# A change to a kernel

A Trainium2 kernel in Tile for eight cores. Each change is traced through the code before it is run; then its result is given, and at the end why.

## The inputs

From the reference program:

~~~python
kernel_name = 'mk_sandwich_d1_jaxref_r8_333c8b'
~~~

The reference program's inputs, by name, type and shape, before any split over the cores:

~~~text
L0_attn_hidden_states: bfloat16 [2, 1024, 512]
L0_attn_Wq: bfloat16 [512, 4096]
L0_attn_Wk: bfloat16 [512, 1024]
L0_attn_Wv: bfloat16 [512, 1024]
L0_attn_Wo: bfloat16 [4096, 512]
L0_ffn_w1: bfloat16 [1376, 512]
L0_ffn_w2: bfloat16 [1376, 512]
L0_ffn_w3: bfloat16 [512, 1376]
~~~

## The kernel

This version passes the check below. Lines that stand in the diff are not repeated here, as marked.

~~~python
import math
import numpy as np
import ml_dtypes
from concourse import mybir, bass
from concourse.kernels.custom_comms.mesh import tile_mesh_allgather_device, tile_mesh_alltoall_device
F32 = mybir.dt.float32
BF = mybir.dt.bfloat16
FP16 = mybir.dt.float16
I16 = mybir.dt.int16
AF = mybir.ActivationFunctionType
OP = mybir.AluOpType
AX = mybir.AxisListType
GROUPS = [list(range(8))]
NT = 1024
CODE = [-1.0, -0.6961928009986877, -0.5250730514526367, -0.39491748809814453, -0.28444138169288635,
        -0.18477343022823334, -0.09105003625154495, 0.0, 0.07958029955625534, 0.16093020141124725,
        0.24611230194568634, 0.33791524171829224, 0.44070982933044434, 0.5626170039176941,
        0.7229568362236023, 1.0]
SCALE = 1.0 / math.sqrt(128.0)
EPS = 1e-5
def input_shard_spec():
    g = ("core_b", "hbm")
    all8 = ("core_a", "core_b", "hbm")
    return {
        "L0_attn_Wq": (None, g),
        "L0_attn_Wk": (None, g),
        "L0_attn_Wv": (None, g),
        "L0_attn_Wo": (g, None),
        "L0_ffn_w1": (all8, None),
        "L0_ffn_w2": (all8, None),
        "L0_ffn_w3": (all8, None),
    }
def _tables():
    bf = ml_dtypes.bfloat16
    half = np.arange(64, dtype=np.float32)
    inv = 1.0 / 10000.0 ** (2.0 * half / 128)
    fr = np.arange(NT, dtype=np.float32)[None, :] * np.concatenate([inv, inv])[:, None]
    cos = np.cos(fr)
    sin = np.sin(fr)
    sin[64:] *= -1.0
    cs = np.stack([cos, sin], axis=1).reshape(128, 2, 2, 512).transpose(0, 2, 1, 3).reshape(128, 2048)
    p = np.arange(128)[:, None]
    a = np.arange(64)[None, :]
# ... lines 44 to 62 stand in the diff
        v = t[:].bitcast(dt)[0:shape[0], 0:m]
        if len(shape) == 3:
            v = v.rearrange("p (a b) -> p a b", a=shape[1])
# ... lines 66 to 71 stand in the diff
    with (
        nc.allow_low_precision("bf16 operands"),
        tc.sbuf_pool(name="const", bufs=1) as cp,
        tc.sbuf_pool(name="big", bufs=1) as big,
        tc.sbuf_pool(name="w2", bufs=2) as w2,
        tc.sbuf_pool(name="w3", bufs=3) as w3,
        tc.psum_pool(name="ps", bufs=1) as ps,
    ):
        nc.scalar.preload_act_table_set("natural_log_exp_and_others")
        k.cp, k.big, k.w2, k.w3, k.ps = cp, big, w2, w3, ps
        setup(tc, k, ins, outs)
        run(tc, k, False)
        flag = nc.values_load(k.bad[0:1, 0:1], min_val=0, max_val=128)
        with tc.If(flag > 0):
            load_x(nc, k)
            run(tc, k, True)
def setup(tc, k, ins, outs):
    nc = tc.nc
    cp, big = k.cp, k.big
    k.out = outs[0][:, :, :]
    k.x = ins["L0_attn_hidden_states"][:, :, :]
    small, cs, bias = _tables()
    t_small = nc.inline_tensor(small, name="tabsmall")
    t_cs = nc.inline_tensor(cs, name="tabcs")
    k.t_bias = nc.inline_tensor(bias, name="tabbias")
    tab = cp.tile([128, 512], BF, name="tab")
    k.wkv = cp.tile([128, 4, 512], BF, name="wkv")
    k.wq = cp.tile([128, 4, 1024], BF, name="wq")
# ... lines 100 to 106 stand in the diff
    xv = k.x.rearrange("b (c p) d -> b c p d", p=128)
    wq = ins["L0_attn_Wq"][:, :].rearrange("(k p) n -> p k n", p=128)
    k.xsrc = xv[bass.ds(b, 1)]
    def ldx(c, n=1):
        nc.sync.dma_start(out=k.x0[c // 4][:, c % 4:c % 4 + n, :],
                          in_=xv[bass.ds(b, 1), c:c + n, :, :].rearrange("o c p d -> p (o c) d"))
    nc.scalar.dma_start(out=tab[:], in_=t_small[:, :])
    ldx(0)
    ldx(1)
    ldx(2, 2)
    nc.scalar.dma_start(out=k.wkv[:, :, 256:512], in_=ins["L0_attn_Wv"][:, :].rearrange("(k p) n -> p k n", p=128))
    nc.scalar.dma_start(out=k.wkv[:, :, 0:256], in_=ins["L0_attn_Wk"][:, :].rearrange("(k p) n -> p k n", p=128))
    tv = t_cs[:, :].rearrange("p (h t f) -> p h t f", h=2, t=2)
    nc.sync.dma_start(out=k.tcs[0][:], in_=tv[:, 0])
    nc.sync.dma_start(out=k.wq[:, :, 0:512], in_=wq[:, :, 0:512])
    ldx(4, 4)
    nc.sync.dma_start(out=k.wq[:, :, 512:1024], in_=wq[:, :, 512:1024])
# ... lines 124 to 149 stand in the diff
NFN = 88064
def nf4_load(tc, k, ins):
    nc = tc.nc
    q = k.n([128, NFW], BF)
    nc.gpsimd.memset(q[:, 2048:NFW], 0.0)
    f1 = ins["L0_ffn_w1"][:, :].flatten()
    f2 = ins["L0_ffn_w2"][:, :].flatten()
    f3 = ins["L0_ffn_w3"][:, :].flatten()
    nc.sync.dma_start(out=q[0:43, 0:2048], in_=f1.rearrange("(p f) -> p f", f=2048))
    nc.sync.dma_start(out=q[43:86, 0:2048], in_=f2.rearrange("(p f) -> p f", f=2048))
    nc.sync.dma_start(out=q[86:128, 0:2048], in_=f3[0:42 * 2048].rearrange("(p f) -> p f", f=2048))
    nc.sync.dma_start(out=q[0:32, 2048:NFW], in_=f3[42 * 2048:NFN].rearrange("(p f) -> p f", f=64))
    return q
def nf4_steps(tc, k):
    nc = tc.nc
    big, w2 = k.big, k.w2
    W, N, NB = NFW, NFN, 33
    q = k.nq
    q3 = q.rearrange("p (b s) -> p b s", s=64)
    am = big.tile([128, NB], F32, name="nfam")
    nc.vector.tensor_reduce(out=am[:], in_=q3, axis=AX.X, op=OP.max, apply_absolute_value=True)
    yield
    rec = big.tile([128, NB], F32, name="nfrec")
    nc.vector.scalar_tensor_tensor(out=rec[:], in0=am[:], scalar=0.0, in1=am[:], op0=OP.is_equal, op1=OP.add)
    nc.vector.reciprocal(rec[:], rec[:])
    nc.vector.tensor_scalar(rec[:], rec[:], 32000.0, None, OP.mult)
    n16 = k.n([128, W], I16)
    nc.vector.tensor_tensor(out=n16.rearrange("p (b s) -> p b s", s=64), in0=q3,
                            in1=rec[:].unsqueeze(2).to_broadcast([128, NB, 64]), op=OP.mult)
    yield
    c16 = [float(np.float16(c)) for c in CODE]
    acc = k.n([128, W], FP16)
    first = True
    for i in range(1, 16):
        bound = float((np.float32(CODE[i - 1]) + np.float32(CODE[i])) * np.float32(0.5)) * 32000.0
        if i >= 8:
            op, d = OP.is_gt, c16[i] - c16[i - 1]
        else:
            op, d = OP.is_le, c16[i - 1] - c16[i]
        if first:
            nc.vector.tensor_scalar(acc, n16, bound, d, op, OP.mult)
            first = False
        else:
            t = k.n([128, W], FP16)
            nc.vector.tensor_scalar(t, n16, bound, d, op, OP.mult)
            nc.vector.tensor_tensor(out=acc, in0=acc, in1=t, op=OP.add)
        yield
    dq = q
    nc.vector.tensor_tensor(out=dq.rearrange("p (b s) -> p b s", s=64),
                            in0=acc.rearrange("p (b s) -> p b s", s=64),
                            in1=am[:].unsqueeze(2).to_broadcast([128, NB, 64]), op=OP.mult)
    scr = nc.dram_tensor("nfscr", [3 * N], BF)[:]
    nc.sync.dma_start(out=scr[0:128 * 2048].rearrange("(p f) -> p f", f=2048), in_=dq[:, 0:2048])
    nc.sync.dma_start(out=scr[128 * 2048:3 * N].rearrange("(p f) -> p f", f=64), in_=dq[0:32, 2048:W])
    w12 = k.n([86, 4, 512], BF)
    w3n = k.n([64, 1376], BF)
    nc.sync.dma_start(out=w12, in_=scr[0:2 * N].rearrange("(t p f) -> p t f", p=86, f=512))
    nc.sync.dma_start(out=w3n, in_=scr[2 * N:3 * N].rearrange("(p f) -> p f", f=1376))
    k.w12, k.w3n = w12, w3n
    yield
def nf4_gather(tc, k):
    nc = tc.nc
    big = k.big
# ... lines 213 to 224 stand in the diff
    m3 = mine[:, 1376:2080].rearrange("p (j d) -> p j d", d=64)
    nc.scalar.activation(m3[:, 0:10, :], pt[:, 0:10, :], AF.Copy)
    nc.scalar.activation(m3[0:96, 10, :], pt[0:96, 10, :], AF.Copy)
    nc.vector.memset(m3[96:128, 10, :], 0.0)
# ... lines 229 to 251 stand in the diff
def load_x(nc, k):
    k.x0 = [k.w2.tile([128, 4, 512], BF, name="x4", bufs=2) for _ in range(2)]
    for hf in range(2):
        nc.sync.dma_start(out=k.x0[hf][:], in_=k.xsrc[:, hf * 4:hf * 4 + 4].rearrange("o c p d -> p (o c) d"))
class Run:
    def __init__(self, tc, k, safe):
        self.tc, self.k, self.nc, self.safe = tc, k, tc.nc, safe
        nc = self.nc
        def bt(shape, dt, name):
            return k.big.tile(shape, dt, name=name)
        self.kr = bt([128, 2, NT + 64], BF, "kr")
# ... lines 263 to 285 stand in the diff
    def norm(self, hf):
        k, nc = self.k, self.nc
        xnT = k.w2.tile([128, 4, 512], BF, name="xnT", bufs=2)
        self.xnT[hf] = xnT
        V, Vs = self.V, self.Vs
# ... lines 291 to 305 stand in the diff
            nc.scalar.activation(V[:, c, :], pv[:, 0:256], AF.Copy)
# ... lines 307 to 374 stand in the diff
            nc.vector.tensor_tensor(out=m2[64:128, :], in0=kb[0:64, :], in1=sn[0:64, :], op=OP.mult)
            krs = kr[:, kv, 64 + t0:64 + t0 + 512]
# ... lines 377 to 386 stand in the diff
        for c in range(hf * 4, hf * 4 + 4):
            if c == 0:
                continue
            for kv in range(2):
                d = k.w3.tile([128, 1], F32, name="dd")
# ... lines 392 to 403 stand in the diff
        t0 = hf * 512
        xnT = self.xnT[hf]
        qc = k.w2.tile([128, 4, 512], BF, name="qc")
        qs = k.w2.tile([128, 4, 512], BF, name="qs")
# ... lines 408 to 432 stand in the diff
        qc, qs, qt = self.q[hf, kv]
        if kv == 0 and cl == 0:
# ... lines 435 to 505 stand in the diff
    tile_mesh_allgather_device(tc, every[:], mine[:], "R P F -> S P R F", replica_groups=GROUPS)
    bad = k.w3.tile([1, 1], F32, name="fbad")
    nc.vector.tensor_reduce(out=bad[:], in_=every[:].rearrange("p r f -> p (r f)"), axis=AX.X, op=OP.max)
    k.bad = k.w3.tile([1, 1], mybir.dt.int32, name="fint")
    nc.vector.tensor_copy(k.bad[:], bad[:])
# ... lines 511 to 609 stand in the diff
~~~

## The check

Each version is built for the chip and then run in the instruction-level simulator with its race detector on. The run must end, and the outputs must be finite and agree with the reference within bounds. A version can fail by a data race, a semaphore race, a deadlock, NaN or inf, wrong values, a read of memory that it has not written, or a refusal by the build. The simulator fills memory that was never written with NaN and refuses most reads of bytes that still belong to an earlier tile. Tile gives a tile its slot at its first write; tiles of one tag take their slots in the order in which the code first writes them, while other ready work may be reordered; a deadlock over slots is found when the kernel is built.

## Change 1, to the kernel above

~~~diff
--- before.py
+++ after.py
@@ -44,19 +44,15 @@
     band = ((p >= a) & (p <= a + 64)).astype(np.float32)
     mk = np.concatenate([band, band], axis=1)
     mk0 = np.concatenate([band * (p >= 64), band], axis=1)
-    causal = np.concatenate([p <= a, p <= a + 64], axis=1).astype(np.float32)
+    causal = (p <= np.arange(128)[None, :]).astype(np.float32)
     small = np.concatenate([np.eye(128, dtype=np.float32), mk, mk0, causal], axis=1)
-    def wide(m):
-        return np.repeat(m.reshape(128, 2, 1, 64), 4, axis=2).reshape(128, 512)
-    bias = np.concatenate([(1.0 - wide(mk)) * -1e30, (1.0 - wide(mk0)) * -1e30], axis=1)
+    bias = np.concatenate([np.tile((1.0 - mk) * -1e30, (1, 4)), np.tile((1.0 - mk0) * -1e30, (1, 4))], axis=1)
     return small.astype(bf), cs.astype(bf), bias.astype(bf)
 class K:
-    def b(self):
-        return self.w2.tile([128, 512], BF, name="b", bufs=16)
-    def f(self):
-        return self.w2.tile([128, 512], F32, name="f", bufs=6)
+    def t(self, tag, bufs, dt=BF, n=512):
+        return self.w2.tile([128, n], dt, name=tag, bufs=bufs)
     def n(self, shape, dt):
-        t = self.w2.tile([128, 2112], BF, name="n4", bufs=5)
+        t = self.w2.tile([128, 2112], BF, name="n4", bufs=4)
         m = 1
         for v in shape[1:]:
             m *= v
@@ -66,6 +62,9 @@
         elif len(shape) == 4:
             v = v.rearrange("p (a b c) -> p a b c", a=shape[1], b=shape[2])
         return v
+    def tr(self):
+        return self.ps.tile([128, 1024], BF, name="tr", bufs=2)
+PIECES = [(0, 4), (4, 2), (6, 2)]
 def kernel(tc, ins, outs):
     nc = tc.nc
     k = K()
@@ -100,7 +99,7 @@
     k.wo = cp.tile([128, 8, 512], BF, name="wo")
     k.tcs = [cp.tile([128, 2, 512], BF, name="tcs%d" % i) for i in range(2)]
     k.x0 = [k.w2.tile([128, 4, 512], BF, name="x4", bufs=2) for _ in range(2)]
-    k.xr = cp.tile([128, 2, 512], BF, name="xr")
+    k.xr = cp.tile([128, len(PIECES), 512], BF, name="xr")
     pid = nc.sync.partition_id()
     b = nc.sync.snap(nc.s_assert_within(pid >> 2, 0, 1))
     ro = nc.sync.snap(pid * 16)
@@ -124,26 +123,23 @@
     k.nq = nf4_load(tc, k, ins)
     nc.sync.dma_start(out=k.tcs[1][:], in_=tv[:, 1])
     nc.sync.dma_start(out=k.wo[:], in_=ins["L0_attn_Wo"][:, :].rearrange("(h p) n -> p h n", p=128))
-    for hf in range(2):
+    for i, (c0, n) in enumerate(PIECES):
         for bb in range(2):
-            for c in range(4):
-                p0 = bb * 64 + c * 16
-                nc.sync.dma_start(out=k.xr[p0:p0 + 16, hf, :], in_=xv[bb, hf * 4 + c, bass.ds(ro, 16), :])
+            for c in range(n):
+                p0 = (bb * n + c) * 16
+                nc.sync.dma_start(out=k.xr[p0:p0 + 16, i, :], in_=xv[bb, c0 + c, bass.ds(ro, 16), :])
     k.cos = [t[:, 0, :] for t in k.tcs]
     k.sin = [t[:, 1, :] for t in k.tcs]
     k.id = tab[:, 0:128]
     def wide(i):
-        t = tab[:, i * 128:(i + 1) * 128].rearrange("p (b a) -> p b a", b=2)
-        return t.unsqueeze(2).to_broadcast([128, 2, 4, 64])
+        return tab[:, i * 128:(i + 1) * 128].unsqueeze(1).to_broadcast([128, 4, 128])
     k.mk, k.mk0, k.causal = wide(1), wide(2), wide(3)
     k.reset = cp.tile([128, 512], BF, name="reset")
     nc.gpsimd.memset(k.reset[:], 1.0)
     nc.gpsimd.memset(k.reset[:].rearrange("p (c t) -> p c t", t=128)[:, :, 0:1], 0.0)
     k.reset = k.reset[:]
-    k.tiny = cp.tile([128, 1], F32, name="tiny")
-    nc.vector.memset(k.tiny[:], 2.0 ** -63)
-    k.ones2 = cp.tile([128, 128], BF, name="ones2")
-    k.ones1 = cp.tile([128, 128], BF, name="ones1")
+    k.ones2 = cp.tile([128, 1], BF, name="ones2")
+    k.ones1 = cp.tile([128, 1], BF, name="ones1")
     nc.vector.memset(k.ones2[:], 2.0)
     nc.vector.memset(k.ones1[:], 1.0)
 NFW = 2112
@@ -213,12 +209,12 @@
     w12, w3n = k.w12, k.w3n
     mine = k.n([128, 2080], BF)
     for w in range(2):
-        pt = k.ps.tile([128, 4, 2, 86], BF, name="tr", bufs=1)
+        pt = k.tr()[:, 0:688].rearrange("p (a b c) -> p a b c", a=4, b=2)
         for dk in range(4):
             for r in range(2):
                 nc.tensor.transpose(pt[:, dk, r, :], w12[:, w * 2 + r, dk * 128:(dk + 1) * 128], k.id[0:86, 0:86])
-        nc.scalar.activation(mine[:, w * 688:(w + 1) * 688], pt[:].rearrange("p a b c -> p (a b c)"), AF.Copy)
-    pt = k.ps.tile([128, 11, 64], BF, name="tr", bufs=1)
+        nc.scalar.activation(mine[:, w * 688:(w + 1) * 688], pt.rearrange("p a b c -> p (a b c)"), AF.Copy)
+    pt = k.tr()[:, 0:704].rearrange("p (a b) -> p a b", a=11)
     for j in range(11):
         m = 128 if j < 10 else 96
         nc.tensor.transpose(pt[0:m, j, :], w3n[:, j * 128:j * 128 + m], k.id[0:64, 0:64])
@@ -229,23 +225,26 @@
     k.dq = big.tile([128, 8, 2080], BF, name="dqall")
     tile_mesh_allgather_device(tc, k.dq[:], mine, "R P F -> S P R F", replica_groups=GROUPS)
 def ln_stats(nc, k, src, name):
-    st = k.w3.tile([128, 6], F32, name=name + "st")
-    mv = k.w3.tile([128, 2], F32, name=name + "mv")
-    rs = k.w3.tile([128, 1], F32, name=name + "rs")
-    nc.vector.bn_stats(out=st[:], in_=src)
-    nc.vector.bn_aggr(out=mv[:], in_=st[:])
-    nc.vector.tensor_scalar(rs[:], mv[:, 1:2], EPS, None, OP.add)
-    nc.scalar.activation(rs[:], rs[:], AF.Ln)
-    nc.scalar.activation(rs[:], rs[:], AF.Exp, scale=-0.5)
+    P = src.shape[0]
+    st = k.w3.tile([128, 6], F32, name=name + "st")[0:P]
+    mv = k.w3.tile([128, 2], F32, name=name + "mv")[0:P]
+    rs = k.w3.tile([128, 1], F32, name=name + "rs")[0:P]
+    nc.vector.bn_stats(out=st, in_=src)
+    nc.vector.bn_aggr(out=mv, in_=st)
+    nc.vector.tensor_scalar(rs, mv[:, 1:2], EPS, None, OP.add)
+    nc.scalar.activation(rs, rs, AF.Ln)
+    nc.scalar.activation(rs, rs, AF.Exp, scale=-0.5)
     return mv, rs
 def psum(k, tag, bufs):
     return k.ps.tile([128, 512], F32, name=tag, bufs=bufs)
+def tr4(k):
+    return k.tr()[:, 0:512].rearrange("p (a b) -> p a b", a=4)
 def sub_max(nc, k, acc, sb):
-    pt = k.ps.tile([128, 4, 128], BF, name="tr", bufs=1)
+    pt = tr4(k)
     for i in range(4):
         nc.tensor.transpose(pt[:, i, :], sb[:, i * 128:(i + 1) * 128], k.id)
     nm = k.w3.tile([128, 4], BF, name="nm")
-    nc.vector.tensor_reduce(out=nm[:], in_=pt[:], axis=AX.X, op=OP.max, negate=True)
+    nc.vector.tensor_reduce(out=nm[:], in_=pt, axis=AX.X, op=OP.max, negate=True)
     for i in range(4):
         nc.tensor.matmul(acc[:, i * 128:(i + 1) * 128], nm[:, i:i + 1].to_broadcast([128, 128]), k.id,
                          start=False, stop=(i == 3), skip_group_check=True)
@@ -263,23 +262,21 @@
         self.krp = bt([128, 2, NT + 64], BF, "krp")
         self.kt = bt([128, 2, NT], BF, "kt")
         self.ktT = bt([128, 2, 8, 128], BF, "ktT")
-        self.E = bt([128, 2, NT], BF, "E")
+        self.E = {}
         self.V = bt([128, 8, 256], BF, "V")
         self.Vs = bt([128, 8, 256], BF, "Vs")
-        self.R = {}
         self.gk = bt([128, 2, 8, 2], F32, "gk")
         self.av = bt([128, 2, 8], F32, "av")
+        self.rk = bt([128, 2, 8], F32, "rk")
+        self.rq = bt([128, 2, 2, 4, 4], F32, "rq")
+        self.rs = bt([128, 8, 2, 4], F32, "rs")
+        self.R = {}
         self.xnT = [None, None]
+        self.q = {}
+        self.oT = {}
         if safe:
             k.nb = k.n([128, 1024], BF)
             nc.sync.dma_start(out=k.nb, in_=k.t_bias[:, :])
-        self.q = {}
-        self.oT = {}
-        self.fe = bt([128, 40], F32, "fe")
-        self.fr = bt([128, 40], F32, "fr")
-        self.nf = 0
-        nc.vector.memset(self.fe[:], 0.0)
-        nc.vector.memset(self.fr[:], 0.0)
         nc.gpsimd.memset(self.kr[:, :, 0:64], 0.0)
         nc.gpsimd.memset(self.krp[:, :, 0:64], 0.0)
         nc.gpsimd.memset(self.Vs[0:64, 0, :], 0.0)
@@ -291,15 +288,15 @@
         for cl in range(4):
             c = hf * 4 + cl
             mv, rs = ln_stats(nc, k, k.x0[hf][:, cl, :], "a")
-            xn = k.b()
-            nc.vector.tensor_scalar(xn[:], k.x0[hf][:, cl, :], mv[:, 0:1], rs[:], OP.subtract, OP.mult)
-            pt = k.ps.tile([128, 4, 128], BF, name="tr", bufs=1)
+            xn = k.t("xn", 2)
+            nc.vector.tensor_scalar(xn[:], k.x0[hf][:, cl, :], mv[:, 0:1], rs, OP.subtract, OP.mult)
+            pt = tr4(k)
             for dk in range(4):
                 nc.tensor.transpose(pt[:, dk, :], xn[:, dk * 128:(dk + 1) * 128], k.id)
-            nc.scalar.activation(xnT[:, :, cl * 128:(cl + 1) * 128], pt[:], AF.Copy)
+            nc.scalar.activation(xnT[:, :, cl * 128:(cl + 1) * 128], pt, AF.Copy)
         for cl in range(4):
             c = hf * 4 + cl
-            pv = psum(k, "pk", 1)
+            pv = psum(k, "pj", 2)
             for dk in range(4):
                 nc.tensor.matmul(pv[:, 0:256], xnT[:, dk, cl * 128:(cl + 1) * 128], k.wkv[:, dk, 256:512],
                                  start=(dk == 0), stop=(dk == 3))
@@ -307,68 +304,53 @@
             nc.vector.tensor_copy(Vs[64:128, c, :], V[0:64, c, :])
             if c < 7:
                 nc.vector.tensor_copy(Vs[0:64, c + 1, :], V[64:128, c, :])
-    def flag(self):
-        i = self.nf
-        self.nf += 1
-        return self.fe[:, i:i + 1], self.fr[:, i:i + 1]
-    def exp(self, out, in_, acc, scale=1.0):
-        if self.safe:
-            self.nc.scalar.activation(out, in_, AF.Exp, scale=scale)
-        else:
-            self.nc.scalar.activation(out, in_, AF.Exp, scale=scale, accum_out=acc)
-    def recip(self, pz, acc):
-        k, nc = self.k, self.nc
-        lz = k.f()
-        nc.scalar.activation(lz[:], pz[:], AF.Ln, bias=k.tiny[:])
-        rz = k.b()
-        if self.safe:
-            nc.scalar.activation(rz[:], lz[:], AF.Exp, scale=-1.0)
-        else:
-            nc.scalar.activation(rz[:], lz[:], AF.Exp, scale=-1.0, accum_out=acc)
-        return rz
     def keys(self, hf):
         k, nc = self.k, self.nc
         t0 = hf * 512
-        xnT, kr, krp, kt, E = self.xnT[hf], self.kr, self.krp, self.kt, self.E
+        xnT, kr, krp, kt = self.xnT[hf], self.kr, self.krp, self.kt
+        E = self.E[hf] = k.big.tile([128, 2, 512], BF, name="E")
         for kv in range(2):
-            fe, fr = self.flag()
-            pk = psum(k, "pk", 1)
+            pk = psum(k, "pj", 2)
             for dk in range(4):
                 nc.tensor.matmul(pk[:], k.wkv[:, dk, kv * 128:(kv + 1) * 128], xnT[:, dk, :],
                                  start=(dk == 0), stop=(dk == 3))
-            kb = k.b()
+            kb = k.t("kb", 2)
             nc.scalar.activation(kb[:], pk[:], AF.Copy)
             if self.safe:
                 sub_max(nc, k, pk, kb)
-            ek = k.b()
-            self.exp(ek[:], pk[:], fe)
-            ab = k.b()
+            ek = k.t("ek", 2)
+            nc.scalar.activation(ek[:], pk[:], AF.Exp)
+            ab = k.t("kx", 2)
             nc.scalar.activation(ab[:], kb[:], AF.Abs)
-            eb = k.f()
+            eb = k.t("f", 4, F32)
             nc.scalar.activation(eb[:], ab[:], AF.Exp, scale=-1.0)
             nc.scalar.activation(eb[:], eb[:], AF.Ln, bias=1.0)
             nc.vector.scalar_tensor_tensor(out=eb[:], in0=kb[:], scalar=0.0, in1=eb[:], op0=OP.min, op1=OP.subtract)
-            Gs = k.f()[:]
+            Gs = k.t("f", 4, F32)[:]
             nc.vector.tensor_tensor_scan(out=Gs, data0=k.reset, data1=eb[:], initial=0.0, op0=OP.mult, op1=OP.add)
             G3 = Gs.rearrange("p (c t) -> p c t", t=128)
             nc.vector.tensor_copy(self.gk[:, kv, hf * 4:hf * 4 + 4, :], G3[:, :, 63:128:64])
-            Gc = k.f()
+            Gc = k.t("f", 4, F32)
             nc.vector.tensor_tensor(out=Gc[:].rearrange("p (c t) -> p c t", t=128), in0=G3,
                                     in1=G3[:, :, 63:64].to_broadcast([128, 4, 128]), op=OP.subtract)
-            nc.scalar.activation(E[:, kv, t0:t0 + 512], Gc[:], AF.Exp, scale=1.0 / 16)
-            pz = psum(k, "z", 1)
-            nc.tensor.matmul(pz[:], k.ones1[:], ek[:], start=True, stop=True)
-            lz = k.f()
-            nc.scalar.activation(lz[:], pz[:], AF.Ln, bias=k.tiny[:])
-            if not self.safe:
-                jk = k.b()
-                nc.scalar.activation(jk[:], lz[:], AF.Exp, scale=-1.0, accum_out=fr)
-            nc.vector.scalar_tensor_tensor(out=lz[:], in0=Gc[:], scalar=1.0 / 16, in1=lz[:], op0=OP.mult, op1=OP.add)
-            wk = k.b()
-            nc.scalar.activation(wk[:], lz[:], AF.Exp, scale=-1.0)
+            nc.scalar.activation(E[:, kv, :], Gc[:], AF.Exp, scale=1.0 / 16)
+            wk = k.t("kx", 2)
+            nc.scalar.activation(wk[:], Gc[:], AF.Exp, scale=-1.0 / 16)
             nc.vector.tensor_tensor(out=kt[:, kv, t0:t0 + 512], in0=ek[:], in1=wk[:], op=OP.mult)
-            m1 = k.b()
-            m2 = k.b()
+            pt = k.tr()
+            zz = pt[:].bitcast(F32)[:, 256:512]
+            for i in range(4):
+                nc.tensor.matmul(zz[:, i:i + 1], ek[:, i * 128:(i + 1) * 128], k.ones1[:, 0:1], start=True, stop=True,
+                                 skip_group_check=True)
+            nc.vector.reciprocal(self.rk[:, kv, hf * 4:hf * 4 + 4], zz[:, 0:4])
+            p4 = pt[:, 0:512].rearrange("p (a b) -> p a b", a=4)
+            for i in range(4):
+                nc.tensor.transpose(p4[:, i, :], kt[:, kv, t0 + i * 128:t0 + (i + 1) * 128], k.id)
+            nc.vector.tensor_tensor(out=self.ktT[:, kv, hf * 4:hf * 4 + 4, :], in0=p4,
+                                    in1=self.rk[:, kv, hf * 4:hf * 4 + 4].unsqueeze(2).to_broadcast([128, 4, 128]),
+                                    op=OP.mult)
+            m1 = k.t("kx", 2)
+            m2 = k.t("kx", 2)
             sn = k.sin[hf]
             nc.vector.tensor_tensor(out=m1[:], in0=kb[:], in1=k.cos[hf], op=OP.mult)
             nc.vector.tensor_tensor(out=m2[0:64, :], in0=kb[64:128, :], in1=sn[64:128, :], op=OP.mult)
@@ -377,10 +359,6 @@
             nc.vector.tensor_tensor(out=krs, in0=m1[:], in1=m2[:], op=OP.add)
             nc.vector.tensor_copy(krp[0:64, kv, 64 + t0:64 + t0 + 512], krs[64:128, :])
             nc.vector.tensor_copy(krp[64:128, kv, 64 + t0:64 + t0 + 512], krs[0:64, :])
-            pt = k.ps.tile([128, 4, 128], BF, name="tr", bufs=1)
-            for i in range(4):
-                nc.tensor.transpose(pt[:, i, :], kt[:, kv, t0 + i * 128:t0 + (i + 1) * 128], k.id)
-            nc.scalar.activation(self.ktT[:, kv, hf * 4:hf * 4 + 4, :], pt[:], AF.Copy)
     def states(self, hf):
         k, nc = self.k, self.nc
         gk, av, R, V = self.gk, self.av, self.R, self.V
@@ -392,12 +370,12 @@
                 nc.vector.tensor_tensor(out=d[:], in0=gk[:, kv, c - 1, 1:2], in1=gk[:, kv, c - 1, 0:1], op=OP.subtract)
                 nc.vector.tensor_tensor(out=d[:], in0=d[:], in1=gk[:, kv, c, 0:1], op=OP.add)
                 nc.scalar.activation(av[:, kv, c:c + 1], d[:], AF.Exp, scale=1.0 / 16)
-                pu = psum(k, "pk", 1)
+                pu = psum(k, "pj", 2)
                 nc.tensor.matmul(pu[:, 0:128], self.ktT[:, kv, c - 1, :], V[:, c - 1, kv * 128:(kv + 1) * 128],
                                  start=True, stop=(c == 1))
                 if c > 1:
                     nc.tensor.matmul(pu[:, 0:128], k.id, R[kv, c - 1][:], start=False, stop=True)
-                R[kv, c] = k.w3.tile([128, 128], BF, name="R", bufs=9)
+                R[kv, c] = k.w3.tile([128, 128], BF, name="R", bufs=6)
                 nc.scalar.activation(R[kv, c][:], pu[:, 0:128], AF.Copy, scale=av[:, kv, c:c + 1])
     def queries(self, hf, kv):
         k, nc = self.k, self.nc
@@ -408,25 +386,24 @@
         qt = k.w2.tile([128, 4, 512], BF, name="qt")
         self.q[hf, kv] = qc, qs, qt
         for h in range(4):
-            fe, fr = self.flag()
-            pq = psum(k, "pq", 2)
+            pq = psum(k, "pj", 2)
             ch = (kv * 4 + h) * 128
             for dk in range(4):
                 nc.tensor.matmul(pq[:], k.wq[:, dk, ch:ch + 128], xnT[:, dk, :], start=(dk == 0), stop=(dk == 3))
-            qb = k.b()
+            qb = k.t("qb", 2)
             nc.scalar.activation(qb[:], pq[:], AF.Copy)
             if self.safe:
                 sub_max(nc, k, pq, qb)
-            eq = k.b()
-            self.exp(eq[:], pq[:], fe)
+            eq = k.t("eq", 2)
+            nc.scalar.activation(eq[:], pq[:], AF.Exp)
             nc.vector.tensor_tensor(out=qc[:, h, :], in0=qb[:], in1=k.cos[hf], op=OP.mult)
             nc.gpsimd.tensor_tensor(out=qs[:, h, :], in0=qb[:], in1=k.sin[hf], op=OP.mult)
-            pz = psum(k, "z", 1)
-            nc.tensor.matmul(pz[:], k.ones2[:], eq[:], start=True, stop=True)
-            rz = self.recip(pz, fr)
-            e2 = k.b()
-            nc.gpsimd.tensor_tensor(out=e2[:], in0=eq[:], in1=self.E[:, kv, t0:t0 + 512], op=OP.mult)
-            nc.vector.tensor_tensor(out=qt[:, h, :], in0=e2[:], in1=rz[:], op=OP.mult)
+            nc.gpsimd.tensor_tensor(out=qt[:, h, :], in0=eq[:], in1=self.E[hf][:, kv, :], op=OP.mult)
+            zz = k.tr()[:].bitcast(F32)
+            for i in range(4):
+                nc.tensor.matmul(zz[:, i:i + 1], eq[:, i * 128:(i + 1) * 128], k.ones2[:, 0:1], start=True, stop=True,
+                                 skip_group_check=True)
+            nc.vector.reciprocal(self.rq[:, hf, kv, h, :], zz[:, 0:4])
     def attend(self, hf, kv, cl):
         k, nc, safe = self.k, self.nc, self.safe
         kr, krp, kt, V, Vs, R = self.kr, self.krp, self.kt, self.V, self.Vs, self.R
@@ -435,71 +412,95 @@
             self.oT[hf] = k.w2.tile([128, 8, 512], BF, name="oT", bufs=1)
         oT = self.oT[hf]
         c = hf * 4 + cl
-        fe, fr = self.flag()
+        ck = slice(cl * 128, (cl + 1) * 128)
+        vv = slice(kv * 128, (kv + 1) * 128)
+        def h4(t):
+            return t.rearrange("p (h q) -> p h q", h=4)
         psS = psum(k, "s", 1)
         if safe:
             nc.tensor.matmul(psS[:], k.id, k.nb[:, 512:1024] if c == 0 else k.nb[:, 0:512],
                              start=True, stop=False, skip_group_check=True)
         for bl in range(2):
             w0 = c * 128 + bl * 64
-            o = psS[:, bl * 256:(bl + 1) * 256]
-            rc = qc[:, :, cl * 128 + bl * 64:cl * 128 + bl * 64 + 64]
-            rs_ = qs[:, :, cl * 128 + bl * 64:cl * 128 + bl * 64 + 64]
-            nc.tensor.matmul(o, kr[:, kv, w0:w0 + 128], rc, start=(not safe), stop=False, skip_group_check=True)
-            nc.tensor.matmul(o, krp[:, kv, w0:w0 + 128], rs_, start=False, stop=True, skip_group_check=True)
+            q0 = cl * 128 + bl * 64
+            o = h4(psS[:])[:, :, bl * 64:bl * 64 + 64]
+            nc.tensor.matmul(o, kr[:, kv, w0:w0 + 128], qc[:, :, q0:q0 + 64],
+                             start=(not safe), stop=False, skip_group_check=True)
+            nc.tensor.matmul(o, krp[:, kv, w0:w0 + 128], qs[:, :, q0:q0 + 64],
+                             start=False, stop=True, skip_group_check=True)
         if safe:
-            sb = k.b()
+            sb = k.t("p", 2)
             nc.scalar.activation(sb[:], psS[:], AF.Copy)
             sub_max(nc, k, psS, sb)
-        p = k.b()
-        self.exp(p[:], psS[:], fe, SCALE)
-        pm = k.b()
-        def w4(t):
-            return t.rearrange("p (b h a) -> p b h a", b=2, h=4)
-        nc.gpsimd.tensor_tensor(out=w4(pm[:]), in0=w4(p[:]), in1=k.mk0 if c == 0 else k.mk, op=OP.mult)
-        pz = psum(k, "z", 1)
-        nc.tensor.matmul(pz[:], k.ones2[:], pm[:], start=True, stop=True)
-        rz = self.recip(pz, fr)
-        pn = k.b()
-        nc.vector.tensor_tensor(out=pn[:], in0=pm[:], in1=rz[:], op=OP.mult)
-        qv = qt[:, :, cl * 128:(cl + 1) * 128].rearrange("p h (b a) -> p b h a", b=2)
-        pA = psum(k, "ao", 2)
-        nc.tensor.matmul(pA[:], kt[:, kv, c * 128:(c + 1) * 128], qv, start=True, stop=True)
-        am = k.b()
-        last = nc.vector.tensor_tensor(out=w4(am[:]), in0=w4(pA[:]), in1=k.causal, op=OP.mult)
-        pO = psum(k, "ao", 2)
-        vv = slice(kv * 128, (kv + 1) * 128)
-        nc.tensor.matmul(pO[:], V[:, c, vv], am[:], start=True, stop=False, skip_group_check=True)
-        if c > 0:
-            nc.tensor.matmul(pO[:], R[kv, c][:], qv, start=False, stop=False, skip_group_check=True)
-        nc.tensor.matmul(pO[:, 0:256], Vs[:, c, vv], pn[:, 0:256], start=False, stop=False, skip_group_check=True)
-        nc.tensor.matmul(pO[:, 256:512], V[:, c, vv], pn[:, 256:512], start=False, stop=True, skip_group_check=True)
-        ov = oT[:, kv * 4:kv * 4 + 4, cl * 128:(cl + 1) * 128].rearrange("p h (b a) -> p b h a", b=2)
-        nc.scalar.activation(ov, w4(pO[:]), AF.Copy)
+        p = k.t("p", 2)
+        nc.scalar.activation(p[:], psS[:], AF.Exp, scale=SCALE)
+        pA = psum(k, "a", 1)
+        nc.tensor.matmul(pA[:], kt[:, kv, c * 128:(c + 1) * 128], qt[:, :, ck], start=True, stop=True)
+        am = k.t("am", 2)
+        nc.vector.scalar_tensor_tensor(out=h4(am[:]), in0=h4(pA[:]), scalar=self.rk[:, kv, c:c + 1], in1=k.causal,
+                                       op0=OP.mult, op1=OP.mult)
+        pm = k.t("pm", 2)
+        nc.gpsimd.tensor_tensor(out=h4(pm[:]), in0=h4(p[:]), in1=k.mk0 if c == 0 else k.mk, op=OP.mult)
+        pg = psum(k, "og", 1)
+        for h in range(4):
+            hs = slice(h * 128, (h + 1) * 128)
+            nc.tensor.matmul(pg[:, hs], am[:, hs], V[:, c, vv], start=True, stop=(c == 0), skip_group_check=True)
+            if c > 0:
+                nc.tensor.matmul(pg[:, hs], qt[:, h, ck], R[kv, c][:], start=False, stop=True, skip_group_check=True)
+        t2 = k.t("t2", 2)
+        for h in range(4):
+            hs = slice(h * 128, (h + 1) * 128)
+            nc.scalar.activation(t2[:, hs], pg[:, hs], AF.Copy, scale=self.rq[:, hf, kv, h, cl:cl + 1])
+        pt = k.tr()
+        zz = pt[:].bitcast(F32)[:, 256:512]
+        for h in range(4):
+            hs = slice(h * 128, (h + 1) * 128)
+            nc.tensor.matmul(zz[:, h:h + 1], pm[:, hs], k.ones2[:, 0:1], start=True, stop=True, skip_group_check=True)
+        po = psum(k, "os", 1)
+        for h in range(4):
+            hs = slice(h * 128, (h + 1) * 128)
+            nc.tensor.matmul(po[0:64, hs], pm[:, h * 128:h * 128 + 64], Vs[:, c, vv], start=True, stop=True,
+                             skip_group_check=True)
+            nc.tensor.matmul(po[64:128, hs], pm[:, h * 128 + 64:h * 128 + 128], V[:, c, vv], start=True, stop=True,
+                             skip_group_check=True)
+        nc.vector.reciprocal(self.rs[:, c, kv, :], zz[:, 0:4])
+        ob = k.t("ob", 2)
+        for h in range(4):
+            hs = slice(h * 128, (h + 1) * 128)
+            last = nc.vector.scalar_tensor_tensor(out=ob[:, hs], in0=po[:, hs], scalar=self.rs[:, c, kv, h:h + 1],
+                                                  in1=t2[:, hs], op0=OP.mult, op1=OP.add)
+        for h in range(4):
+            hs = slice(h * 128, (h + 1) * 128)
+            nc.tensor.transpose(pt[:, hs], ob[:, hs], k.id)
+        nc.scalar.activation(oT[:, kv * 4:kv * 4 + 4, ck], h4(pt[:, 0:512]), AF.Copy)
         return last
-    def project(self, hf):
+    def project(self, hf, cl, part, slot):
         k, nc = self.k, self.nc
-        oT = self.oT[hf]
-        part = k.w2.tile([128, 4, 512], BF, name="x4", bufs=2)
-        for cl in range(4):
-            pw = psum(k, "pk", 1)
-            for h in range(8):
-                nc.tensor.matmul(pw[:], oT[:, h, cl * 128:(cl + 1) * 128], k.wo[:, h, :], start=(h == 0), stop=(h == 7))
-            nc.scalar.activation(part[:, cl, :], pw[:], AF.Copy)
-        recv = k.w2.tile([128, 8, 512], BF, name="rx", bufs=2)[0:64]
-        tile_mesh_alltoall_device(self.tc, recv, part[:], "R (S a) c f -> S (c a) R f", replica_groups=GROUPS)
+        pw = psum(k, "pj", 2)
+        for h in range(8):
+            nc.tensor.matmul(pw[:], self.oT[hf][:, h, cl * 128:(cl + 1) * 128], k.wo[:, h, :], start=(h == 0), stop=(h == 7))
+        nc.scalar.activation(part[:, slot, :], pw[:], AF.Copy)
+    def exchange(self, part, n):
+        k = self.k
+        recv = k.w2.tile([128, 8, 512], BF, name="rx", bufs=2)[0:n * 16]
+        tile_mesh_alltoall_device(self.tc, recv, part, "R (S a) c f -> S (c a) R f", replica_groups=GROUPS)
         return recv
 def raise_flags(tc, k, r):
     nc = tc.nc
-    m = k.w3.tile([128, 4], F32, name="fm")
-    nc.vector.tensor_reduce(out=m[:, 0:1], in_=r.fe[:], axis=AX.X, op=OP.max)
-    nc.vector.tensor_reduce(out=m[:, 1:2], in_=r.fr[:], axis=AX.X, op=OP.max)
-    nc.vector.tensor_scalar(m[:, 2:3], m[:, 0:1], 2.0 ** 50, None, OP.is_gt)
-    nc.vector.tensor_scalar(m[:, 3:4], m[:, 1:2], 2.0 ** 40, None, OP.is_gt)
+    m = k.t("f", 4, F32)[:, 0:144]
+    nc.vector.tensor_copy(m[:, 0:16], r.rk[:].rearrange("p a b -> p (a b)"))
+    nc.vector.tensor_copy(m[:, 16:80], r.rq[:].rearrange("p a b c d -> p (a b c d)"))
+    nc.vector.tensor_copy(m[:, 80:144], r.rs[:].rearrange("p a b c -> p (a b c)"))
+    g = k.t("f", 4, F32)[:, 0:144]
+    nc.vector.tensor_scalar(g, m, 2.0 ** -50, None, OP.is_ge)
+    nc.vector.tensor_scalar(m, m, 2.0 ** 50, None, OP.is_le)
+    nc.vector.tensor_tensor(out=g, in0=g, in1=m, op=OP.mult)
+    ok = k.w3.tile([128, 1], F32, name="fok")
+    nc.vector.tensor_reduce(out=ok[:], in_=g, axis=AX.X, op=OP.min)
     fb = k.w3.tile([128, 1], BF, name="fb")
-    nc.vector.tensor_tensor(out=fb[:], in0=m[:, 2:3], in1=m[:, 3:4], op=OP.max)
-    pt = psum(k, "z", 1)
-    nc.tensor.matmul(pt[:, 0:1], k.ones1[:], fb[:], start=True, stop=True)
+    nc.vector.tensor_scalar(fb[:], ok[:], 0.5, None, OP.is_lt)
+    pt = k.tr()[:].bitcast(F32)
+    nc.tensor.matmul(pt[0:1, 0:1], k.ones1[:], fb[:], start=True, stop=True)
     mine = k.w3.tile([1, 16], BF, name="fmine")
     nc.vector.tensor_copy(mine[:], pt[0:1, 0:1].to_broadcast([1, 16]))
     every = k.w3.tile([1, 8, 16], BF, name="fevery")
@@ -511,99 +512,122 @@
 def run(tc, k, safe):
     r = Run(tc, k, safe)
     steps = nf4_steps(tc, k) if not safe else iter(())
-    def attend(hf, kv, n):
-        for cl in range(4):
-            last = r.attend(hf, kv, cl)
-            if not safe:
-                with tc.issue_after(last.ins):
-                    for _ in range(n):
-                        next(steps, None)
+    def attend(hf, kv, cl, n):
+        last = r.attend(hf, kv, cl)
+        if not safe:
+            with tc.issue_after(last.ins):
+                for _ in range(n):
+                    next(steps, None)
+    def part():
+        return k.w2.tile([128, 4, 512], BF, name="x4", bufs=2)
     r.norm(0)
     r.keys(0)
     r.queries(0, 0)
     r.states(0)
-    attend(0, 0, 1)
+    for cl in range(4):
+        attend(0, 0, cl, 2)
+    r.queries(0, 1)
     r.norm(1)
     r.keys(1)
-    r.queries(0, 1)
-    attend(0, 1, 1)
-    recv0 = r.project(0)
+    for cl in range(4):
+        attend(0, 1, cl, 2)
+    pt = part()
+    for cl in range(4):
+        r.project(0, cl, pt, cl)
+    recv0 = r.exchange(pt[:], 4)
+    r.states(1)
     r.queries(1, 0)
-    r.states(1)
-    attend(1, 0, 2)
     r.queries(1, 1)
-    attend(1, 1, 1)
+    attend(1, 0, 0, 4)
+    attend(1, 1, 0, 1)
     if not safe:
         nf4_gather(tc, k)
+    pt = part()
+    r.project(1, 0, pt, 0)
+    attend(1, 0, 1, 0)
+    attend(1, 1, 1, 0)
+    r.project(1, 1, pt, 1)
+    recv1 = r.exchange(pt[:, 0:2], 2)
+    attend(1, 0, 2, 0)
+    attend(1, 1, 2, 0)
+    r.project(1, 2, pt, 2)
+    ffn(tc, k, 0, recv0)
+    attend(1, 0, 3, 0)
+    attend(1, 1, 3, 0)
+    if not safe:
         raise_flags(tc, k, r)
-    recv1 = r.project(1)
-    ffn(tc, k, 0, recv0)
+    r.project(1, 3, pt, 3)
+    recv2 = r.exchange(pt[:, 2:4], 2)
     ffn(tc, k, 1, recv1)
-def ffn(tc, k, hf, recv):
+    ffn(tc, k, 2, recv2)
+def ffn(tc, k, piece, recv):
     nc = tc.nc
-    w2, w3 = k.w2, k.w3
+    w2 = k.w2
+    c0, n = PIECES[piece]
+    hp = n * 16
+    P = 2 * hp
     rv = recv.rearrange("p (b t u) f -> p b t u f", b=2, t=2)
-    r1 = k.n([64, 2, 2, 512], BF)
+    r1 = k.n([hp, 2, 2, 512], BF)
     for b in range(2):
         nc.vector.tensor_tensor(out=r1[:, b], in0=rv[:, b, 0], in1=rv[:, b, 1], op=OP.add)
-    at = k.f()
+    at = k.t("f", 4, F32)[0:P]
     for b in range(2):
-        nc.vector.tensor_tensor(out=at[b * 64:(b + 1) * 64, :], in0=r1[:, b, 0], in1=r1[:, b, 1], op=OP.add)
-    mv, rs = ln_stats(nc, k, at[:], "b")
-    y1 = k.f()
-    nc.vector.tensor_scalar(at[:], at[:], mv[:, 0:1], rs[:], OP.subtract, OP.mult)
-    nc.vector.tensor_tensor(out=y1[:], in0=at[:], in1=k.xr[:, hf, :], op=OP.add)
-    mv, rs = ln_stats(nc, k, y1[:], "c")
-    xn = k.b()
-    nc.vector.tensor_scalar(xn[:], y1[:], mv[:, 0:1], rs[:], OP.subtract, OP.mult)
-    pt = k.ps.tile([128, 4, 128], BF, name="tr", bufs=1)
+        nc.vector.tensor_tensor(out=at[b * hp:(b + 1) * hp, :], in0=r1[:, b, 0], in1=r1[:, b, 1], op=OP.add)
+    mv, rs = ln_stats(nc, k, at, "b")
+    y1 = k.t("y1", 2, F32)[0:P]
+    nc.vector.tensor_scalar(at, at, mv[:, 0:1], rs, OP.subtract, OP.mult)
+    nc.vector.tensor_tensor(out=y1, in0=at, in1=k.xr[0:P, piece, :], op=OP.add)
+    mv, rs = ln_stats(nc, k, y1, "c")
+    xn = k.t("xn", 2)[0:P]
+    nc.vector.tensor_scalar(xn, y1, mv[:, 0:1], rs, OP.subtract, OP.mult)
+    pt = tr4(k)
     for dk in range(4):
-        nc.tensor.transpose(pt[:, dk, :], xn[:, dk * 128:(dk + 1) * 128], k.id)
-    xT = k.b()[:].rearrange("p (a b) -> p a b", a=4)
-    nc.scalar.activation(xT, pt[:], AF.Copy)
+        nc.tensor.transpose(pt[:, dk, 0:P], xn[:, dk * 128:(dk + 1) * 128], k.id[0:P, 0:P])
+    xT = k.t("kx", 2)[:].rearrange("p (a b) -> p a b", a=4)
+    nc.scalar.activation(xT[:, :, 0:P], pt[:, :, 0:P], AF.Copy)
     hh = k.n([128, 1376], BF)
     hT = k.n([128, 11, 128], BF)
     for i in range(4):
-        pg = psum(k, "pq", 2)
-        pu = psum(k, "s", 1)
+        pg = psum(k, "pj", 2)[0:P, 0:344]
+        pu = psum(k, "s", 1)[0:P, 0:344]
         for w, dst in ((0, pg), (1, pu)):
             for dk in range(4):
                 o = w * 688 + dk * 172
-                nc.tensor.matmul(dst[:, 0:344], xT[:, dk, :], k.dq[:, 2 * i:2 * i + 2, o:o + 172],
+                nc.tensor.matmul(dst, xT[:, dk, 0:P], k.dq[:, 2 * i:2 * i + 2, o:o + 172],
                                  start=(dk == 0), stop=(dk == 3))
-        sg = k.b()[:, 0:344]
-        nc.scalar.activation(sg, pg[:, 0:344], AF.Exp, scale=-1.0)
+        sg = k.t("kb", 2)[0:P, 0:344]
+        nc.scalar.activation(sg, pg, AF.Exp, scale=-1.0)
         nc.vector.tensor_scalar(sg, sg, 1e18, None, OP.min)
-        lg = k.f()[:, 0:344]
+        lg = k.t("f", 4, F32)[0:P, 0:344]
         nc.scalar.activation(lg, sg, AF.Ln, bias=1.0)
         nc.scalar.activation(sg, lg, AF.Exp, scale=-1.0)
-        nc.vector.tensor_tensor(out=lg, in0=sg, in1=pg[:, 0:344], op=OP.mult)
-        nc.vector.tensor_tensor(out=hh[:, i * 344:(i + 1) * 344], in0=lg, in1=pu[:, 0:344], op=OP.mult)
+        nc.vector.tensor_tensor(out=lg, in0=sg, in1=pg, op=OP.mult)
+        nc.vector.tensor_tensor(out=hh[0:P, i * 344:(i + 1) * 344], in0=lg, in1=pu, op=OP.mult)
     for j0 in (0, 4, 8):
-        n = min(4, 11 - j0)
-        pt = k.ps.tile([128, 4, 128], BF, name="tr", bufs=1)
-        for j in range(j0, j0 + n):
-            m = 128 if j < 10 else 96
-            nc.tensor.transpose(pt[0:m, j - j0, :], hh[:, j * 128:j * 128 + m], k.id)
+        m = min(4, 11 - j0)
+        pt = tr4(k)
+        for j in range(j0, j0 + m):
+            w = 128 if j < 10 else 96
+            nc.tensor.transpose(pt[0:w, j - j0, 0:P], hh[0:P, j * 128:j * 128 + w], k.id[0:P, 0:P])
         if j0 < 8:
-            nc.scalar.activation(hT[:, j0:j0 + n, :], pt[:, 0:n, :], AF.Copy)
+            nc.scalar.activation(hT[:, j0:j0 + m, 0:P], pt[:, 0:m, 0:P], AF.Copy)
         else:
-            nc.scalar.activation(hT[:, 8:10, :], pt[:, 0:2, :], AF.Copy)
-            nc.scalar.activation(hT[0:96, 10, :], pt[0:96, 2, :], AF.Copy)
-    pf = psum(k, "pq", 2)
+            nc.scalar.activation(hT[:, 8:10, 0:P], pt[:, 0:2, 0:P], AF.Copy)
+            nc.scalar.activation(hT[0:96, 10, 0:P], pt[0:96, 2, 0:P], AF.Copy)
+    pf = psum(k, "pj", 2)[0:P]
     w3v = k.dq[:, :, 1376:2080].rearrange("p r (j d) -> p r j d", d=64)
     for j in range(11):
         m = 128 if j < 10 else 96
-        nc.tensor.matmul(pf[:], hT[0:m, j, :], w3v[0:m, :, j, :], start=(j == 0), stop=(j == 10))
-    mv, rs = ln_stats(nc, k, pf[:], "d")
-    yo = k.f()
-    nc.vector.tensor_scalar(yo[:], pf[:], mv[:, 0:1], rs[:], OP.subtract, OP.mult)
-    yb = k.b()
-    nc.vector.tensor_tensor(out=yb[:], in0=yo[:], in1=y1[:], op=OP.add)
-    ev = w2.tile([128, 8, 512], BF, name="rx", bufs=2)
-    tile_mesh_allgather_device(tc, ev[:], yb[:], "R P F -> S P R F", replica_groups=GROUPS)
+        nc.tensor.matmul(pf, hT[0:m, j, 0:P], w3v[0:m, :, j, :], start=(j == 0), stop=(j == 10))
+    mv, rs = ln_stats(nc, k, pf, "d")
+    yo = k.t("f", 4, F32)[0:P]
+    nc.vector.tensor_scalar(yo, pf, mv[:, 0:1], rs, OP.subtract, OP.mult)
+    yb = k.t("ek", 2)[0:P]
+    nc.vector.tensor_tensor(out=yb, in0=yo, in1=y1, op=OP.add)
+    ev = w2.tile([128, 8, 512], BF, name="rx", bufs=2)[0:P]
+    tile_mesh_allgather_device(tc, ev, yb, "R P F -> S P R F", replica_groups=GROUPS)
     ovw = k.out.rearrange("b (c r a) d -> b c a r d", c=8, r=8)
     for b in range(2):
-        for c in range(4):
-            p0 = b * 64 + c * 16
-            nc.sync.dma_start(out=ovw[b, hf * 4 + c], in_=ev[p0:p0 + 16, :, :])
+        for c in range(n):
+            p0 = (b * n + c) * 16
+            nc.sync.dma_start(out=ovw[b, c0 + c], in_=ev[p0:p0 + 16, :, :])
~~~

### Trace

**Step 1. Hunks in the diff's order.**
- `_tables`: `causal` is written as one comparison, still [128,128], and `bias` is tiled four times.
- `K`: `b()`/`f()` give way to `t(tag, bufs)`; `n4` goes from 5 to 4 buffers; `tr()` takes one bank with two buffers.
- `setup`: `xr` has three pieces, masks broadcast over heads, `ones1`/`ones2` are [128,1], and `tiny` is gone.
- `nf4_gather`, `ln_stats`, `sub_max`: views of `tr`, and partition-sliced statistics.
- `Run.__init__`: adds `rk`, `rq`, `rs`; `E` becomes a tile per half; `fe`/`fr` are gone.
- `norm`, `keys`: PSUM tag `pj` with 2 buffers, column sums in `zz`, `ktT` scaled by `rk`.
- `states`: `pu` moves to `pj`; `R` goes from 9 to 6 buffers.
- `queries`, `attend`: unnormalised `qt`, output [query, d], tags `a`, `og`, `os`.
- `project`, `exchange`, `raise_flags`, `run`, `ffn`: three pieces, new order, new flag test.

**Step 2. PSUM space.** The tags are `tr` 2, `pj` 2, `s` 1, `a` 1, `og` 1 and `os` 1. That is 8 banks of 2 KiB, exactly the eight that exist. The old names `pk`, `pq`, `z` and `ao` have no caller in the printed lines.

**Step 3. Table layout.** `small` is 128+128+128+128 = 512 columns, matching `tab`. In `mk`, columns run (block, a), and `h4` views scores as (head, 128 queries), so `unsqueeze(1)` aligns them. `np.tile(..., (1, 4))` gives 512 columns per bias, agreeing with `k.nb[:, 0:512]`.

**Step 4. Does sharing a bank between `zz` and the transposes lose data?** `zz` is fp32 columns 256..511, bytes 1024..2047; `p4` is bytes 0..1023. Each sum is one matmul with `start=True`, so cleared bits affect no later accumulation, and by the Trainium skill's page on PSUM clearing leaves data alone. `reciprocal` reads `zz` before the transposes in code, and Tile serialises two engines on one bank. The values survive.

**Step 5. Groups in `pg` and `psS`.** For h=0 the code issues `start=True` on columns 0..127, then the `R` matmul with `start=False`. Only then does h=1 start and clear the bank's bits. Each group is finished before the next clear. In `po`, outputs at partitions 0..63 and 64..127 accumulate nothing.

**Step 6. The algebra.** `zz[:, i]` is `eq[:, slice].T @ ones2`, one value per query on its partition, and `t2` applies `rq[:, hf, kv, h, cl]` per query. `rk` scales per key in `am` and in `ktT`. `Vs` goes with block 0 and `V` with block 1, as before.

**Step 7. `E` in `big`, one buffer.** `keys(1)` writes the second `E` tile, while `queries(0, 1)` reads the first. The new `run` calls `r.queries(0, 1)` before `r.keys(1)`, so the slot frees without a cycle.

**Step 8. `n4` with four buffers.** During the NF4 steps `q`, `n16`, `acc` and one `t` are live: 4. In the safe run `nb`, `r1`, `hh` and `hT` are live: 4. The generator yields 2+15+1 = 18 times. The calls before the gather make 8+8+4+1 = 21, so `k.w12` exists.

**Step 9. `rx` with two buffers.** `recv0` and `recv1` fill both slots. `ev` of piece 0 takes `recv0`'s slot after its reads. `recv2` can follow that `ev`, and `ev` of piece 1 can follow `recv1`. Each release has its readers earlier in the code.

**Step 10. SBUF bytes per partition, 32-byte padded.**
- `big`: 4352·2 + 4096·4 + 2048 + 33280 + 768 + 320 = 61504.
- `const`: 4096 + 8192·2 + 4096 + 3072 + 1024·2 + 64 = 29760.
- `w2`: 16896 + 8192 + 8192 + 24576 + 8192 + 16384 + 8192 + 4096 + 11·2048 = 117248.
- `w3`: 1152 (statistics) + 192 (`nm`, `dd`) + 1536 (`R`) + 1248 (flag tiles) = 4128.

The sum is 212640 against about 212,800. It fits by less than 200 bytes on the printed names. Buffers of left-out code cannot be counted.

**Step 11. Do six `R` slots suffice?** In `states(0)`, c = 1, 2, 3 with two `kv` makes six tiles. Their readers are the next `pu` and `attend(0, kv, c)`. All `attend(0, ...)` calls precede `r.states(1)`, and `R[kv, 3]` is last read by the c=4 matmul, so these six can be released.

In `states(1)`, c runs 4, 5, 6, 7 with two `kv`: eight tiles. First writes come in code order:
- c=4: `R[0,4]`, `R[1,4]`.
- c=5: `R[0,5]`, `R[1,5]`.
- c=6: `R[0,6]`, `R[1,6]`, six slots held.
- c=7: `R[0,7]` needs a seventh.

`R[0,4]` is read by `nc.tensor.matmul(pg[:, hs], qt[:, h, ck], R[kv, c][:], ...)` in `attend(1, 0, 0)`. The other five also have readers in `attend(1, ...)`. All of those calls stand after `r.states(1)`.

**Step 12. Can other ready work run ahead and free a slot?** `attend(1, 0, 0)` does not itself need `R[0,7]`, so reordering might rescue it. It needs `qt` from `queries(1, 0)`, whose `pq` is a `pj` tile. The c=7 `pu` tiles are also `pj`, and both precede that `pq` in code.

`pu(0,7)` takes one `pj` slot. Its only evacuation is `nc.scalar.activation(R[kv, c][:], pu[:, 0:128], ...)`, which waits for an `R` slot. `pu(1,7)` takes the other `pj` slot, and `R[1,7]` must follow `R[0,7]`. The first `pq` of `queries(1, 0)` cannot go ahead of them, since tiles of one tag are first written in code order, and no third slot exists.

The cycle: `pq` needs `pj`; `pj` needs `R[0,7]` written; `R[0,7]` needs an earlier `R` released; that needs `attend(1, ...)`; `attend(1, ...)` needs `qt`, hence `pq`. `queries(1, 1)` uses `pj` too and opens no way out. It holds on every schedule.

**Step 13. Remaining places.** `rk`, `rq` and `rs` are fully written before `raise_flags`, which follows `attend(1, 1, 3)`. The second `part` tile is written in slots 0..3 and exchanged by pairs after each pair is written. In `ffn`, partition starts 64 and 32 (`hp`) are quadrant starts, and `xr` rows 0..P-1 are loaded for each piece.

**Step 14. Weighing.** The arithmetic, PSUM layout and flags close. The SBUF total is tight but fits on what is printed. The certain fault is `R` at 6 buffers with eight live states made before the queries that would consume them, locked through the two `pj` banks. The forecast is a deadlock over slots, found when the kernel is built.

Verdict before the run: it deadlocks (chance of passing: 4 in 100).

### Result

The version deadlocked.

~~~text
concourse.bass_interp.DeadlockException: Deadlock detected!
Tile R_1320 (needed by I-1321, InstActivation from kernel.py::379) is waiting for a slot of tag 'R' (without tag= or offset=, a tile's tag is its name) of pool 'w3' (bufs=6); all of that tag's slots are held by R_1266, R_1275, R_1284, R_1293, R_1302, R_1311.
Tile pj_1334 (needed by I-1335, InstMatmult from kernel.py::392) is waiting for a slot of tag 'pj' (without tag= or offset=, a tile's tag is its name) of pool 'ps' (bufs=2); all of that tag's slots are held by pj_1317, pj_1326.
If the tiles on a line above must be live at the same time, raise bufs= for their tag or give some of them another tag.
Core 0, ins I-1330, InstActivation from kernel.py::379 deadlocked waiting for instruction I-1321, InstActivation from kernel.py::379 to start in instruction I-1330
Core 0, ins I-1336, InstMatmult from kernel.py::392 deadlocked waiting for instruction I-1335, InstMatmult from kernel.py::392 to start in instruction I-1336
Core 0, ins I-1337, InstMatmult from kernel.py::392 deadlocked waiting for instruction I-1336, InstMatmult from kernel.py::392 to start in instruction I-1337
Core 0, ins I-1340, InstActivation from kernel.py::394 deadlocked waiting for instruction I-1338, InstMatmult from kernel.py::392 to complete in instruction I-1340
Core 0, ins I-1342, InstActivation from kernel.py::398 deadlocked waiting for instruction I-1340, InstActivation from kernel.py::394 to start in instruction I-1342
Core 0, ins I-1343, InstTensorTensor from kernel.py::399 deadlocked waiting for instruction I-1340, InstActivation from kernel.py::394 to complete in instruction I-1343
Core 0, ins I-1344, InstTensorTensor from kernel.py::400 deadlocked waiting for instruction I-1340, InstActivation from kernel.py::394 to complete in instruction I-1344
Core 0, ins I-1345, InstTensorTensor from kernel.py::401 deadlocked waiting for instruction I-1342, InstActivation from kernel.py::398 to complete in instruction I-1345
[cut]
~~~

## Trying a fix

Steps 11 and 12 found this: R_1320 is R[0,7] and I-1321 its write; R_1266 through R_1311 are chunks 4 to 6; pj_1317 and pj_1326 are the c=7 sums; pj_1334 is the first query tile. Deferring chunk 7 breaks the cycle without extra SBUF.

~~~diff
--- before.py
+++ after.py
@@ -360,8 +360,8 @@
             nc.vector.tensor_copy(krp[0:64, kv, 64 + t0:64 + t0 + 512], krs[64:128, :])
             nc.vector.tensor_copy(krp[64:128, kv, 64 + t0:64 + t0 + 512], krs[0:64, :])
-    def states(self, hf):
+    def states(self, lo, hi):
         k, nc = self.k, self.nc
         gk, av, R, V = self.gk, self.av, self.R, self.V
-        for c in range(hf * 4, hf * 4 + 4):
+        for c in range(lo, hi):
             if c == 0:
                 continue
@@ -524,5 +524,5 @@
     r.keys(0)
     r.queries(0, 0)
-    r.states(0)
+    r.states(0, 4)
     for cl in range(4):
         attend(0, 0, cl, 2)
@@ -536,9 +536,10 @@
         r.project(0, cl, pt, cl)
     recv0 = r.exchange(pt[:], 4)
-    r.states(1)
+    r.states(4, 7)
     r.queries(1, 0)
     r.queries(1, 1)
     attend(1, 0, 0, 4)
     attend(1, 1, 0, 1)
+    r.states(7, 8)
     if not safe:
         nf4_gather(tc, k)
~~~

Chunks 4 to 6 fill exactly six slots. Both attends of chunk 4 then read R[0,4] and R[1,4] before chunk 7 asks for slots, and no query waits behind its pj tiles. R[kv,7] still precedes its only readers, attend(1, kv, 3). SBUF and PSUM totals stay unchanged. The remaining risk is a fault hidden by the deadlock: exchanges on slices of one part tile, or values. Chance of passing: 66 in 100.

The patched version passed the check.

The run confirms that deferring chunk 7 removes the deadlock: the patched version passed the check, though it was not run on a chip. That cures the fault with six `R` slots and both `pj` buffers kept. It gives up making all of the second half's states before the queries; chunk 7 now comes after the first two `attend(1, ...)` calls. No other printed tag shows the same slip.

## Why change 1 failed

What decides the case is that Tile gives out a tag's slots in code order of first writes, and takes a slot back only after its readers. Reordering helps only where the reader's producers need no slot behind the blocked tile.

Before the change, `bufs=9` for `R` held all eight states, the separate tags `pk` and `pq` kept a waiting state from blocking the queries, and `r.queries(1, 0)` stood before `r.states(1)`.

On a chip. The build stops while the instructions are being ordered, so no program exists and nothing reaches a chip.

The trace in hindsight. The forecast was right. Steps 11 and 12 decided it, and both hold.

One step is false. Step 8: "`nb`, `r1`, `hh` and `hT` are live: 4". The last read of `r1` makes `at`, before `hh` is written, so no more than three of these need be live together, and four buffers still suffice.

The other sums recount: 8 banks, 18 yields against 21 calls, and 212640 of about 212,800 bytes. The patched version keeps the same printed tiles and passed, so it settles the doubt about space, the `tr` bank sharing and the `rx` slots under the check. No second fault showed, and the verdict did not rest on left-out lines.

To carry over. When a change cuts `bufs` of a tag, merges tags or moves the writes of a tag's tiles ahead of the code that feeds their readers, count the tiles written before the first of them can be released. If they outnumber the slots, check whether the producers of the releasing reader need a slot, in PSUM or in SBUF, that is held behind the blocked write.
